# A change to a kernel

A Trainium2 kernel in raw Bass. Each change is traced through the code before it is run; then its result is given, and at the end why.

## The inputs

The reference program's inputs, by name, type and shape:

~~~text
x: float32 [8, 512, 256]
ctx_1024: float32 [8, 512, 256]
L0_attn_Wq: float32 [256, 256]
L0_attn_bq: float32 [256]
L0_attn_Wk: float32 [256, 256]
L0_attn_bk: float32 [256]
L0_attn_Wv: float32 [256, 256]
L0_attn_bv: float32 [256]
L0_attn_Wp: float32 [256, 256]
L0_attn_bp: float32 [256]
L0_xattn_W_Q: float32 [16, 256, 64]
L0_xattn_W_K: float32 [16, 256, 64]
L0_xattn_W_V: float32 [16, 256, 64]
L0_xattn_W_O: float32 [16, 64, 256]
L0_xattn_b_Q: float32 [16, 64]
L0_xattn_b_K: float32 [16, 64]
L0_xattn_b_V: float32 [16, 64]
L0_xattn_b_O: float32 [256]
L0_ffn_Wg: float32 [8, 256]
L0_ffn_W1: float32 [8, 512, 256]
L0_ffn_b1: float32 [8, 512]
L0_ffn_W2: float32 [8, 512, 256]
L0_ffn_b2: float32 [8, 512]
L0_ffn_W3: float32 [8, 256, 512]
L0_ffn_b3: float32 [8, 256]
~~~

## The kernel

This version passes the check below. Parts that the changes do not touch are left out, as marked.

~~~python
from contextlib import ExitStack
import numpy as np
import concourse.bass as bass
from concourse import mybir
F32 = mybir.dt.float32
F32R = mybir.dt.float32r
BF16 = mybir.dt.bfloat16
FP8 = mybir.dt.float8e4
U32 = mybir.dt.uint32
I32 = mybir.dt.int32
ALU = mybir.AluOpType
ACT = mybir.ActivationFunctionType
AX_X = mybir.AxisListType.X
P = 128
NB, SEQ, DIM = 8, 512, 256
TOK = NB * SEQ
TT = SEQ // P
DC = DIM // P
LIN_D = 16
HEADS, HD = 16, 64
PAIRS = HEADS // 2
INNER = HEADS * HD
UNITS = HEADS * TT
ORDER = (3, 0, 2, 1)
NE, FF, TOPK = 8, 512, 2
FC = FF // P
ROWTILES = TOK // P
MOE_TILES = TOK * TOPK // P + NE - 1
LIST_COLS = MOE_TILES + 2
HOT = 8
# ... lines 31 to 41 left out
C_IDENT, C_TRI, C_BLOCK, C_IOTA, C_LANE = 0, P, 2 * P, 3 * P, 4 * P
C_CODE = C_LANE + 8
C_MASK = C_CODE + ROWTILES
C_COLS = C_MASK + SEQ
def constants():
# ... lines 47 to 57 left out
    t[:, C_MASK + SEQ - P:C_MASK + SEQ] = np.where(c > r, FAR, 0.0)
# ... lines 59 to 65 left out
def at(i, per, k):
    return i * per + k
TABLE_OWN = ([(2 * TT * p + 1, "V", p + 1) for p in range(PAIRS - 1)]
             + [(2 * TT * p + n, job, p + 2) for p in range(PAIRS - 2) for n, job in ((3, "K"), (6, "Q"))])
TABLE_FIRST = [(9 if job == ("V", 1) else n, *job) for n, *job in TABLE_OWN for job in [tuple(job)]]
TABLE_TAIL = [(3, "wo", 0), (4, "wo", 1), (6, "wo", 2), (8, "wo", 3), (15, "x2T", 0), (18, "x2T", 1), (21, "gate", 0)]
TABLE_NEXT = [(12, "kv", 0), (13, "kv", 1), (19, "kv", 2), (20, "kv", 3), (23, "q", 0), (26, "q", 1), (28, "vTk", 0),
              (31, "vTkWp", 0), (38, "y", 0), (39, "y", 1), (51, "x1T", 0), (53, "x1T", 1),
              (52, "K", 0), (54, "Q", 0), (57, "V", 0), (59, "K", 1), (62, "Q", 1)]
class Round:
    def __init__(self, i, base, norms, own=True, tail=True, ahead=True):
        self.i, self.base = i, base
        self.own, self.tail, self.ahead = own, tail, ahead
        self.tail_norm, self.ahead_norm = norms, norms + (1 if tail else 0)
        first = own and not tail
        self.table = sorted((TABLE_FIRST if first else TABLE_OWN) * own + TABLE_TAIL * tail + TABLE_NEXT * ahead)
    def number(self, job, k=0):
        return self.base + [(j, n) for _, j, n in self.table if j not in "KQ"].index((job, k))
    def slot(self, u):
        return [(job, k) for s, job, k in self.table if s == u]
def in_bank7(table):
    return sum(job not in "KQ" for _, job, _ in table)
PER_ROUND = in_bank7(TABLE_OWN + TABLE_TAIL + TABLE_NEXT)
# ... lines 89 to 94 stand in the diff
    return Round(0, in_bank7(TABLE_NEXT), 1, tail=False)
def middle_round(i):
    return Round(i, i * PER_ROUND + BEFORE_0, i * 2)
def last_round():
    return Round(NB - 1, (NB - 1) * PER_ROUND + BEFORE_0, 2 * NB - 2, ahead=False)
def epilogue():
    return Round(NB, NB * PER_ROUND - in_bank7(TABLE_TAIL), 2 * NB - 1, own=False, ahead=False)
PRODUCTS = NB * PER_ROUND
PROLOGUE = ([("kv", t) for t in range(TT)] + [("q", 0), ("q", 1), ("vTk", 0), ("vTkWp", 0), ("y", 0), ("y", 1),
                                               ("K", 0), ("x1T", 0), ("x1T", 1), ("Q", 0)])
V0_SLOT = 7
WEIGHT_PARTS = (("K", 0), ("Q", 0), ("V", 0), ("K", 1), ("Q", 1), ("V", 1))
# ... lines 107 to 113 left out
def score_bank(r, u):
    return at(r.i + 1, UNITS, u) % 3
def decoder_kernel(nc, x, xT, cT, Wq, Wk, Wv, Wp, bq, bk, bv, bp, WQ, WK, WV, WO, bQ, bK, bV, bO,
# ... lines 117 to 119 left out
    with ExitStack() as ctx:
        def sb(name, shape, dt=F32):
            return ctx.enter_context(nc.sbuf_tensor(name, shape, dt))
        def sem(name):
            return ctx.enter_context(nc.semaphore(name))
        PS = ctx.enter_context(nc.psum_tensor("PS", [P, 8, 512], F32))
# ... lines 126 to 128 left out
        tri_b = sb("tri_b", [P, P], BF16)
        ones_b = sb("ones_b", [P, P], BF16)
        logits = sb("logits", [P, ROWTILES, NE])
        gates = sb("gates", [P, ROWTILES, TOPK])
        w1H = sb("w1H", [P, NE * DC * FF], F32R)
        with nc.sbuf_tensor("w2H_raw", [P, NE * DC * FF], F32) as w2H_raw:
# ... lines 135 to 149 stand in the diff
            n = int(np.prod(shape)) * (4 if dt in (F32, F32R, U32, I32) else 2 if dt == BF16 else 1) // 4
            a = used[stage]
            used[stage] += n
            assert used[stage] <= ARENA, used
            v = arena[:, a:a + n]
            if dt != F32:
                v = v.bitcast(dt)
            if len(shape) > 1:
                names = "abc"[:len(shape)]
                v = v.rearrange(f"p ({' '.join(names)}) -> p {' '.join(names)}",
                                **dict(zip(names[1:], shape[1:])))
            return v
# ... lines 162 to 164 left out
        bp_b = view(0, DIM)
        bV_b = view(0, INNER)
        xT_s, cT_s = view(0, DC, SEQ), view(0, DC, SEQ)
        xr_s = view(0, TT, DIM)
        kv_s = view(0, TT, 2 * DIM)
        ek_s, rk_s = view(0, DIM), view(0, DIM)
# ... lines 171 to 184 stand in the diff
        stats1, mv1, rstd1 = view(0, TT, 8), view(0, TT, 2), view(0, TT)
        V_s = view(0, 2, TT, P)
        prob = view(0, BUFS, SEQ)
# ... lines 188 to 194 stand in the diff
        magic_w = [prob[:, 4:6], prob[:, 6:8]] + [magic_s] * 4
        w1_raw, w2_raw = view(1, NE * DC * FF), view(1, NE * DC * FF)
        W2_EARLY = (EARLY - NE * DC * FF) // (DC * FF)
        xgT_space = view(1, 4 * DIM)
        w3_sb = view(1, NE * FC * DIM)
        b3_b = view(1, NE * DIM)
        mark = used[1]
# ... lines 202 to 205 left out
        used[1] -= 2 * HOT * P // 2
# ... lines 207 to 210 left out
        before = view(1, ROWTILES, NE)
        etiles, etiles_i = view(1, NE), view(1, NE, dt=I32)
        cum_a, cum_b = view(1, NE), view(1, NE)
        slot = view(1, TOPK, ROWTILES)
# ... lines 215 to 227 left out
        used[1] = mark
        xg = view(1, ROWBUFS, DIM + TOPK)
        b1_t, b2_t = view(1, 2, FF), view(1, 2, FF)
        g_s, v_s = view(1, 2, FF), view(1, 2, FF)
        yo = view(1, 2, DIM)
        used[1] = 0
        xx, oo = view(1, DEPTH, GT, DIM), view(1, STORES, GT, DIM)
        stats4, mv4, rstd4, shift4 = view(1, DEPTH, GT, 8), view(1, DEPTH, GT, 2), view(1, DEPTH, GT), view(1, DEPTH, GT)
        s_const, s_wq, s_wkv, s_bkv = sem("const_in"), sem("wq_in"), sem("wk_wv_in"), sem("bk_bv_in")
        s_wp, s_bias, s_wo = sem("wp_bp_in"), sem("bQ_bK_bV_in"), sem("wo_in")
        s_wraw = [sem(f"raw_weights_in{q}") for q in range(6)]
        s_w1, s_w2, s_w2end, s_w3 = sem("w1_in"), sem("w2_in"), sem("w2_end_in"), sem("w3_b3_in")
        s_b = [sem(f"tile_bias_in{h}") for h in range(2)]
        s_negI = sem("neg_ident")
        s_wOH, s_wOL = sem("wO_rounded"), sem("wO_rest")
        r_w1h, r_w1l, r_w2h, r_w2l = sem("w1_rounded"), sem("w1_rest"), sem("w2_rounded"), sem("w2_rest")
        s_cb, s_wexp, s_wmag, s_wadd, s_wcvt = sem("consts_bf16"), sem("w_exponents"), sem("w_magic"), sem("w_added"), sem("w_rounded")
        s_nbQ, s_wscaled = sem("scaled_bQ"), sem("scaled_WQ")
        s_xT, s_xr, s_cT, s_x2out = sem("xT_in"), sem("x_rows_in"), sem("ctx_in"), sem("x2_out")
# ... lines 247 to 252 stand in the diff
        d_st, d_mv, d_x1, d_xq, d_x2 = sem("ln_stats"), sem("ln_mean_var"), sem("x1_rows"), sem("x1q_rows"), sem("x2_rows_sb")
        d_min, d_inv, d_t, a_z = sem("row_min"), sem("row_inv"), sem("probT1_sb"), sem("Z_rounded")
        g_ca, g_cq, g_res, g_ve, g_rs, g_n, g_res2 = sem("ctx_added"), sem("ctx_rounded"), sem("x_plus_bias"), sem("var_eps"), sem("rstd"), sem("prob_normed"), sem("x1_plus_bias")
        r_d, r_e, r_pre, r_hot, r_list, r_tab = sem("route_dve"), sem("route_exp"), sem("prefix_mm"), sem("hot_ready"), sem("list_mm"), sem("tables_ready")
        r_gap = sem("logit_gap")
        r_lane, r_tile, r_low, r_high = sem("lane_hot"), sem("tile_hot"), sem("code_low"), sem("code_high")
        s_sum, s_gate = sem("sum_rows_set"), sem("gates_out")
        m_in, m_out = [sem(f"tokens_in{h}") for h in range(ROWBUFS)], [sem(f"rows_out{h}") for h in range(2)]
        c_in, s_out = [sem(f"mix_in{h}") for h in range(DEPTH)], [sem(f"out_stored{h}") for h in range(STORES)]
        m_xt, m_xs, m_g, m_v, m_ht, m_o = sem("xgT_mm"), sem("xgT_sb"), sem("g_mm"), sem("v_mm"), sem("hT_mm"), sem("o_mm")
        m_pick = sem("slot_gate_picked")
        p_w2 = sem("w2_rest_mm")
        m_xh, m_gb, m_vb, m_si_, m_h, m_hs, m_yo = sem("xgT_rounded"), sem("g_bias"), sem("v_bias"), sem("silu"), sem("h_sb"), sem("hT_sb"), sem("yo_sb")
        c_sh, c_st, c_mv, c_ve, c_rs, c_o = sem("mix_shift"), sem("mix_stats"), sem("mix_mv"), sem("mix_ve"), sem("mix_rstd"), sem("mix_out")
        s_passed = sem("waits_passed")
# ... lines 268 to 279 left out
        raw_of, rounded_of = dict(K=WK, Q=WQ, V=WV), dict(K=wK, Q=wQ, V=wV)
        @block.sync
        def _(sp):
            def load_transposed(i):
                sp.dma_start(xT_s, xT[:, ds(i * SEQ, SEQ)].rearrange("(c p) t -> p c t", p=P)).then_inc(s_xT, 16)
                sp.dma_start(cT_s, cT[:, ds(i * SEQ, SEQ)].rearrange("(c p) t -> p c t", p=P)).then_inc(s_cT, 16)
            def load_rows(i):
                sp.dma_start(xr_s, x[ds(i * SEQ, SEQ), :].rearrange("(a p) d -> p a d", p=P)).then_inc(s_xr, 16)
            def load_raw(j):
                name, n = WEIGHT_PARTS[j]
                sp.dma_start(raw_w[j], raw_of[name][:, n * SEQ:(n + 1) * SEQ].rearrange("(c p) n -> p c n", p=P)).then_inc(s_wraw[j], 16)
            sp.dma_start(wk, Wk.rearrange("(c p) n -> p c n", p=P)).then_inc(s_wkv, 16)
            sp.dma_start(wv, Wv.rearrange("(c p) n -> p c n", p=P)).then_inc(s_wkv, 16)
            sp.dma_start(xT_s, xT[:, 0:SEQ].rearrange("(c p) t -> p c t", p=P)).then_inc(s_xT, 16)
# ... lines 294 to 298 left out
            sp.dma_start(cst[:, :], consts).then_inc(s_const, 16)
            sp.dma_start(cT_s, cT[:, 0:SEQ].rearrange("(c p) t -> p c t", p=P)).then_inc(s_cT, 16)
            sp.dma_start(wp, Wp.rearrange("(c p) n -> p c n", p=P)).then_inc(s_wp, 16)
            sp.dma_start(bp_b, bp.partition_broadcast(P)).then_inc(s_wp, 16)
            load_rows(0)
            load_raw(1)
            sp.dma_start(bQ_c, bQ.rearrange("(c p) -> p c", p=P), allow_slow_non_contiguous=True).then_inc(s_bias, 16)
            sp.dma_start(bK_c, bK.rearrange("(c p) -> p c", p=P), allow_slow_non_contiguous=True).then_inc(s_bias, 16)
# ... lines 307 to 311 left out
            wait_read(sp, prologue().number("vTk"))
            load_raw(2)
            load_raw(3)
            wait_read(sp, prologue().number("y", 1))
            load_raw(5)
            sp.wait_ge(s_const, 16)
            sp.dma_start(sum_d[TOK:TOK + P, :], cst[:, 0:DIM]).then_inc(s_sum, 16)
            def store_x2(i):
# ... lines 320 to 337 stand in the diff
                             w[a:b].rearrange("e (c p) f -> p e c f", p=P)).then_inc(done, 16)
            load_w(w2_raw, W2T, 0, W2_EARLY, s_w2)
            load_w(w1_raw, W1T, 0, NE, s_w1)
            store_x2(NB - 1)
            wait_read(sp, PRODUCTS - 2)
            wait_read(sp, PRODUCTS - 1)
            sp.wait_ge(s_x2out, 32 * NB)
# ... lines 345 to 351 left out
            for n in range(MOE_TILES):
# ... lines 353 to 355 left out
                sp.dma_start(b1_t[:, n % 2, :], b1[ds(e * FF, FF)].partition_broadcast(P)).then_inc(s_b[n % 2], 16)
                sp.dma_start(b2_t[:, n % 2, :], b2[ds(e * FF, FF)].partition_broadcast(P)).then_inc(s_b[n % 2], 16)
# ... lines 358 to 373 left out
        def _(pe):
            mm = nc.tensor.matmul
            B6 = PS[:, 6, :]
            def q_features(r, m):
                B7 = PS[:, bank_of(r.number("q", m)), :]
                pe.wait_ge(s_xT, at(r.i, 16, 32))
                for k in range(DC):
                    last = mm(B7, wq[:, k, m * P:(m + 1) * P], xT_s[:, k, :], start=k == 0, stop=k == DC - 1)
                return last
            def kv_rows(r, t):
                B7 = PS[:, bank_of(r.number("kv", t)), :]
                pe.wait_ge(s_xT, at(r.i, 16, 32))
                for n, w in enumerate((wk, wv)):
                    for k in range(DC):
                        last = mm(B7[:, n * DIM:(n + 1) * DIM], xT_s[:, k, t * P:(t + 1) * P], w[:, k, :],
                                  start=k == 0, stop=k == DC - 1)
                return last
            def vTk(r):
                B7 = PS[:, bank_of(r.number("vTk")), :]
                pe.wait_ge(d_kf, at(r.i, TT, 2 * TT))
                for g in range(DC):
                    for t in range(TT):
                        last = mm(B7[:, g * P:(g + 1) * P], kv_s[:, t, DIM + g * P:DIM + (g + 1) * P],
                                  kv_s[:, t, g * P:(g + 1) * P], start=t == 0, stop=t == TT - 1)
                return last
            def vTkWp(r):
                B7 = PS[:, bank_of(r.number("vTkWp")), :]
                wait_read(pe, r.number("vTk"))
                for g in range(DC):
                    last = mm(B7[:, g * DIM:(g + 1) * DIM], bd_s[:, g, :], wp[:, g, :], start=True, stop=True)
# ... lines 404 to 419 left out
            def proj_k(r, p):
                if p == 0:
                    pe.wait_ge(g_cq, at(r.i, 1, 2))
                if r.i == 0 and p == PAIRS // 2:
                    pe.wait_ge(s_wcvt, 4)
# ... lines 425 to 427 left out
            def proj_q(r, p):
                if p == 0:
                    wait_read(pe, r.number("x1T", 1))
                if r.i == 0 and p == PAIRS // 2:
                    pe.wait_ge(s_wscaled, 2)
                for k in range(DC):
                    last = mm(B6, wQ[:, k, p * P:(p + 1) * P], x1qT_s[:, k, :], start=k == 0, stop=k == DC - 1)
                return last
            def proj_v(r, p):
                B7 = PS[:, bank_of(r.number("V", p)), :]
                if r.i == -1:
                    pe.wait_ge(s_wcvt, 3)
                if r.i == 0 and p == PAIRS // 2:
                    pe.wait_ge(s_wcvt, 6)
                for t in range(TT):
                    for k in range(DC):
                        last = mm(B7[:, t * P:(t + 1) * P], cq_s[:, k, t * P:(t + 1) * P], wV[:, k, p * P:(p + 1) * P],
                                  start=k == 0, stop=k == DC - 1)
                return last
            def out_rows(r, t):
                B7 = PS[:, bank_of(r.number("wo", t)), :]
                pe.wait_ge(d_z, at(r.i, PAIRS, 0))
                pe.wait_ge(s_wOL, 2)
                pe.wait_ge(s_wo, 16 * 3)
                for p in range(PAIRS):
                    for n, (z_part, w_part) in enumerate(((ZH, wOH), (ZH, wOL), (ZL, wOH))):
                        last = mm(B7[:, 0:DIM], z_part[:, p, t * P:(t + 1) * P], w_part[:, p, :], start=p == 0 and n == 0,
                                  stop=p == PAIRS - 1 and n == 2)
# ... lines 456 to 462 left out
            def gate(r):
                B7 = PS[:, bank_of(r.number("gate")), :]
                wait_read(pe, r.number("x2T", DC - 1))
                for t in range(TT):
                    for k in range(DC):
                        last = mm(B7[:, t * NE:(t + 1) * NE], x2T_s[:, k, t * P:(t + 1) * P], wg[:, k, :],
                                  start=k == 0, stop=k == DC - 1)
                return last
            def product(r, job, k):
                if job in ("K", "Q"):
                    wait_past(pe, d_z, r.i, PAIRS, k - 2 + (PAIRS if k < 2 else 0))
                    wait_past(pe, d_l, r.i, 2 * PAIRS, kq_events(job, k) - 1)
                    (proj_k if job == "K" else proj_q)(r, k).then_inc(p_kq, 1)
# ... lines 476 to 495 left out
                    last = lin_rows(r, k)
                else:
                    last = x1T(r, k)
                last.then_inc(p7, 1)
            def scores(r, u):
                p, t, _ = unit(u)
# ... lines 502 to 516 stand in the diff
                wait_past(pe, (a_t, d_t)[e], r.i, UNITS // 2, u // 2)
                for j in range(t + 1):
                    last = nc.tensor.transpose(PS[:, 4 + e, j * P:(j + 1) * P], prob[:, u % BUFS, j * P:(j + 1) * P], ident)
                last.then_inc(p_t, 1)
            def weighted(r, p):
                pe.wait_ge(a_t, at(r.i, UNITS // 2, TT * (p + 1)))
                pe.wait_ge(d_t, at(r.i, UNITS // 2, TT * (p + 1)))
# ... lines 524 to 528 left out
                wait_past(pe, d_z, r.i, PAIRS, p)
                pe.wait_ge(d_l, at(r.i, 2 * PAIRS, 2 * p + 6 if r.ahead else min(2 * p + 6, 2 * PAIRS) if r.own else 0))
                for j in range(TT):
                    for e in range(2):
                        last = mm(PS[e * HD:(e + 1) * HD, 6, j * P:SEQ], V_s[:, p % 2, j, e * HD:(e + 1) * HD],
                                  PT[2 * (p % 2) + e][:, j, j * P:SEQ], start=j == 0, stop=j == TT - 1)
                last.then_inc(p_z, 1)
            def run(r):
                for u in range(0, UNITS, 2):
                    p, n = divmod(u, 2 * TT)
                    if u + LOOK < UNITS or r.ahead:
                        scores(r, u + LOOK)
                    transposes(r, u)
                    for job, k in r.slot(u):
                        product(r, job, k)
                    if r.i == 0 and u + 1 == V0_SLOT:
                        product(prologue(), "V", 0)
                    transposes(r, u + 1)
                    if n == 0 and (p >= 1 or r.tail):
                        weighted(r, p - 1)
                    for job, k in r.slot(u + 1):
                        product(r, job, k)
            for job, k in PROLOGUE:
# ... lines 552 to 557 left out
                elif (job, k) == ("K", 0):
                    pe.wait_ge(s_wcvt, 1)
                elif (job, k) == ("x1T", 0):
                    pe.wait_ge(s_cb, 3)
                    pe.wait_ge(s_const, 16)
                elif (job, k) == ("Q", 0):
                    pe.wait_ge(s_wscaled, 1)
                product(prologue(), job, k)
            scores(prologue(), UNITS)
            product(prologue(), "K", 1)
            scores(prologue(), UNITS + 2)
            product(prologue(), "Q", 1)
            scores(prologue(), UNITS + 4)
            run(first_round())
            for i in range(1, NB - 1):
                run(middle_round(i))
            run(last_round())
            def w2_rest(e):
                pe.wait_ge(r_w2h, e + 1)
                for n in range(2):
                    half = 2 * e + n
                    part = slice(half * FF, (half + 1) * FF)
                    if half >= 3:
                        pe.wait_ge(r_w2l, half - 2)
                    bank = PS[:, REST_BANKS[half % 3], :]
                    mm(bank, ident, w2_raw[:, part], start=True, stop=False)
                    mm(bank, neg_ident[:, :], w2H[:, part], start=False, stop=True).then_inc(p_w2, 1)
            weighted(epilogue(), -1)
            for _, job, k in epilogue().table:
                if (job, k) == ("x2T", 0):
                    pe.wait_ge(s_negI, 1)
                    pe.wait_ge(d_z, at(NB, PAIRS, 0))
# ... lines 590 to 594 left out
            mm(PS[:, 1, 0:ROWTILES * NE], ones_b[:, :], both_b, start=True, stop=True).then_inc(r_pre, 1)
# ... lines 596 to 614 left out
            def up(e, h, bank, w_high, w_low, done):
                wH, wL = (w[:, ds(e * (DC * FF), DC * FF)] for w in (w_high, w_low))
                for k in range(DC):
                    for n, (x_part, w_part) in enumerate(((xgTH, wH), (xgTH, wL), (xgTL, wH))):
                        last = mm(PS[:, bank + h, :], x_part[:, h, k * P:(k + 1) * P], w_part[:, k * FF:(k + 1) * FF],
# ... lines 620 to 624 left out
            def up_v(e, s, nth, h):
                up(e, h, 3, w2H, w2L, m_v)
# ... lines 627 to 631 left out
            def down(e, s, nth, h, bank_read, value):
# ... lines 633 to 635 left out
                for f in range(FC):
                    last = mm(PS[:, 6, 0:DIM], hT[:, f * P:(f + 1) * P], w_e[:, f * DIM:(f + 1) * DIM],
# ... lines 638 to 665 left out
        def _(act):
            A = nc.scalar.activation
            B6 = PS[:, 6, :]
            def read(r, job, k):
                if job not in ("K", "Q", "x1T", "x2T", "q", "vTkWp"):
                    return
                if job == "q" and k > 0:
                    act.wait_ge(d_qf, at(r.i, DC, DC + k))
                if job == "q" and r.i == 0:
# ... lines 675 to 682 stand in the diff
                if job == "x1T":
                    A(x1qT_s[:, k, :], B7, ACT.Copy).then_inc(x7[r.number(job, k) % 2], 1)
                elif job == "x2T":
                    A(x2T_s[:, k, :], B7, ACT.Copy).then_inc(x7[r.number(job, k) % 2], 1)
                elif job == "vTkWp":
                    A(m_s.rearrange("p a b -> p (a b)"), B7, ACT.Copy).then_inc(x7[r.number(job, k) % 2], 1)
                else:
                    A(q_s[:, k, :], B7, ACT.Exp, bias=bq_c[:, k:k + 1])
                    A(rq_s, B7, ACT.Relu, bias=bq_c[:, k:k + 1]).then_inc(x7[r.number(job, k) % 2], 1)
            def k_exp_relu(r, t):
                wait_read(act, r.number("kv", t))
                wait_past(act, d_kf, r.i, TT, TT + t)
                A(ek_s, kv_s[:, t, 0:DIM], ACT.Exp)
                A(rk_s, kv_s[:, t, 0:DIM], ACT.Relu).then_inc(a_k, 1)
            def exps(r, u):
                n = (unit(u)[1] + 1) * P
                act.wait_ge(d_min, at(r.i, UNITS, u + 1))
                b = u % BUFS
                A(prob[:, b, 0:n], prob[:, b, 0:n], ACT.Exp, bias=smin[:, b:b + 1], scale=-1.0,
                  accum_out=ssum[:, b:b + 1]).then_inc(a_e, 1)
            def wo_high(half):
                part = slice(half * PAIRS // 2, (half + 1) * PAIRS // 2)
                act.wait_ge(s_wo, 16 * 3)
                A(wOH[:, part], wO_raw[:, part], ACT.Copy).then_inc(s_wOH, 1)
            def z_rows(r, p):
                act.wait_ge(p_z, at(r.i, PAIRS, p + 1))
                if p == 0 and r.tail:
                    act.wait_ge(p7, r.number("wo", TT - 1) + 1)
                A(ZH[:, p % PAIRS, :], B6, ACT.Copy).then_inc(a_z, 1)
            def run(r):
                for u in range(UNITS):
                    p, t, e = unit(u)
                    if u % (2 * TT) == 2 and (p >= 1 or r.tail):
                        z_rows(r, p - 1)
                    for job, k in r.slot(u - 1):
                        read(r, job, k)
                    if e == 0:
                        act.wait_ge(p_t, at(r.i, UNITS, u + 1))
                        A(PT[2 * (p % 2)][:, 0:t + 1, t * P:(t + 1) * P],
                          PS[:, 4, 0:(t + 1) * P].rearrange("p (a b) -> p a b", b=P), ACT.Copy).then_inc(a_t, 1)
                    if u + LOOK < UNITS or r.ahead:
                        exps(r, u + LOOK)
                    for job, k in r.slot(u - 2):
                        if job == "kv":
                            k_exp_relu(r, k)
                    if r.i == 0 and u in WO_HIGH:
                        wo_high(WO_HIGH[u])
            act.wait_ge(s_wq, 16 * 2)
            for job, k in PROLOGUE:
                if (job, k) == ("K", 0):
                    act.wait_ge(s_bias, 16 * 3)
                    A(nbQ, bQ_c, ACT.Copy, scale=-1.0 / HD ** 0.5).then_inc(s_nbQ, 1)
                elif (job, k) == ("Q", 0):
                    act.wait_ge(s_nbQ, 1)
                read(prologue(), job, k)
                if job == "kv":
                    k_exp_relu(prologue(), k)
            exps(prologue(), UNITS)
            exps(prologue(), UNITS + 1)
            read(prologue(), "K", 1)
            exps(prologue(), UNITS + 2)
            exps(prologue(), UNITS + 3)
            read(prologue(), "Q", 1)
            exps(prologue(), UNITS + 4)
            exps(prologue(), UNITS + 5)
            run(first_round())
            for i in range(1, NB - 1):
                run(middle_round(i))
            run(last_round())
            z_rows(epilogue(), -1)
            def round_w1(e):
                part = slice(e * DC * FF, (e + 1) * DC * FF)
                A(w1H[:, part], w1_raw[:, part], ACT.Copy).then_inc(r_w1h, 1)
            def round_w2(e):
                part = slice(e * DC * FF, (e + 1) * DC * FF)
                A(w2H[:, part], w2_raw[:, part], ACT.Copy).then_inc(r_w2h, 1)
            def rest_w2(e):
                for half in (2 * e, 2 * e + 1):
                    act.wait_ge(p_w2, half + 1)
                    A(w2L[:, half * FF:(half + 1) * FF], PS[:, REST_BANKS[half % 3], :], ACT.Copy).then_inc(r_w2l, 1)
# ... lines 763 to 775 left out
            A(gates[:, :, 1], gap, ACT.Exp).then_inc(r_e, 1)
# ... lines 777 to 789 left out
            for c in range(ROWTILES * TOPK // HOT):
                low = C_LANE + 2 + c * HOT // ROWTILES
# ... lines 792 to 794 left out
                for m in range(POOL_HOT, HOT):
                    A(code_hot[:, c % 2, m, LIST_COLS:], tile_hot[:, c % 2, m], ACT.Copy, scale=float((c * HOT + m) % ROWTILES))
                A(code_hot[:, c % 2, :, 0:LIST_COLS], tile_hot[:, c % 2], ACT.Copy, scale=cst[:, low:low + 1]).then_inc(r_low, 1)
            for e in range(6, NE):
                rest_w2(e)
            def tokens_high(s, nth, h):
                act.wait_ge(m_xt, at(s, 1, 1))
                A(xgTH[:, h, :], PS[:, 0, 0:DIM], ACT.Copy).then_inc(m_xh, 1)
            def silu(s, nth, h):
                act.wait_ge(m_gb, at(s, 1, 1))
                A(g_s[:, h, :], g_s[:, h, :], ACT.Silu).then_inc(m_si_, 1)
            def hidden(s, nth, h):
                act.wait_ge(m_ht, at(s, 1, 1))
                A(hT[:, :], PS[:, 5, :], ACT.Copy).then_inc(m_hs, 1)
# ... lines 809 to 817 left out
            for i in range(GROUPS):
# ... lines 819 to 821 left out
                for t in range(GT):
                    A(oo[:, i % STORES, t, :], xx[:, i % DEPTH, t, :], ACT.Identity, bias=shift4[:, i % DEPTH, t:t + 1],
                      scale=rstd4[:, i % DEPTH, t:t + 1]).then_inc(c_o, 1)
        @block.vector
        def _(ve):
            V = nc.vector
            def row_stats(t, pre, st, pre_done, value, done_st):
                ve.wait_ge(pre_done, value)
                V.bn_stats(st[:, t, 0:6], pre[:, t, :]).then_inc(done_st, 1)
            def mean_var(t, st, mvt, done_st, value, done_mv):
                wait_alone(ve, done_st, value)
                V.bn_aggr(mvt[:, t, :], st[:, t, 0:6]).then_inc(done_mv, 1)
            B6 = PS[:, 6, :]
            def read(r, job, k):
# ... lines 836 to 845 stand in the diff
                if job == "y":
                    ve.wait_ge(g_res, at(r.i, 1, 2))
                if job == "kv" and r.i == 0:
                    ve.wait_ge(s_wcvt, 4)
                ve.wait_ge(p7, r.number(job, k) + 1)
                B7 = PS[:, bank_of(r.number(job, k)), :]
                if job == "V":
                    V.tensor_tensor(V_s[:, k % 2], B7.rearrange("p (a b) -> p a b", b=P),
                                    bV_b[:, k * P:(k + 1) * P].unsqueeze(1).to_broadcast([P, TT, P]), ALU.add).then_inc(x7[r.number(job, k) % 2], 1)
                elif job == "wo":
                    V.tensor_tensor(x1_s[:, k, :], B7[:, 0:DIM], x1_s[:, k, :], ALU.add).then_inc(x7[r.number(job, k) % 2], 1)
# ... lines 857 to 859 left out
                elif job == "kv":
                    V.tensor_tensor(kv_s[:, k, :], B7, bkv_b, ALU.add).then_inc(x7[r.number(job, k) % 2], 1)
# ... lines 862 to 864 left out
                else:
                    V.tensor_tensor(xr_s[:, 2 * k:2 * k + 2, :], B7.rearrange("p (a b) -> p a b", b=DIM),
                                    xr_s[:, 2 * k:2 * k + 2, :], ALU.add).then_inc(x7[r.number(job, k) % 2], 1)
            def q_feature(r, m):
                wait_read(ve, r.number("q", m))
                V.scalar_tensor_tensor(q_s[:, m, :], q_s[:, m, :], 1.0, rq_s, ALU.min, ALU.add).then_inc(d_qf, 1)
            def k_feature(r, t):
                ve.wait_ge(a_k, at(r.i, TT, TT + t + 1))
                V.scalar_tensor_tensor(kv_s[:, t, 0:DIM], ek_s, 1.0, rk_s, ALU.min, ALU.add).then_inc(d_kf, 1)
# ... lines 874 to 879 stand in the diff
            def lin_stats(r, t):
                row_stats(t, xr_s, stats1, x7[r.number("y", t // 2) % 2], r.number("y", t // 2) // 2 + 1, d_st)
            def lin_mean_var(r):
                for t in range(TT):
                    mean_var(t, stats1, mv1, d_st, at(r.ahead_norm, TT, t + 1), d_mv)
            def x1q_rows(r, half):
                if half == 0:
                    wait_alone(ve, g_rs, at(r.ahead_norm, 1, 1))
                for t in (2 * half, 2 * half + 1):
                    V.tensor_scalar(x1q_s[:, t, :], xr_s[:, t, :], mv1[:, t, 0:1], rstd1[:, t:t + 1], ALU.subtract, ALU.mult,
# ... lines 890 to 895 left out
            def x2_rows(r, half):
                if half == 0:
                    ve.wait_ge(g_rs, at(r.tail_norm, 1, 1))
                for t in (2 * half, 2 * half + 1):
                    V.tensor_scalar(x1_s[:, t, :], x1_s[:, t, :], mv[:, t, 0:1], rstd[:, t:t + 1], ALU.subtract, ALU.mult)\
                     .then_inc(d_x2, 1)
            def x1_rows(r, half):
                if r.tail and half == 0:
                    wait_alone(ve, s_x2out, at(r.i, 32, 0))
                if not r.tail and half == 0:
                    ve.wait_ge(s_wcvt, 5)
                for t in (2 * half, 2 * half + 1):
                    V.tensor_scalar(x1_s[:, t, :], xr_s[:, t, :], mv1[:, t, 0:1], rstd1[:, t:t + 1], ALU.subtract, ALU.mult)\
                     .then_inc(d_x1, 1)
            def row_min(r, u):
                n = (unit(u)[1] + 1) * P
                ve.wait_ge(p_s, at(r.i, UNITS, u + 1))
                b = u % BUFS
                wait_past(ve, p_t, r.i, UNITS, u - BUFS + 1)
                V.tensor_tensor_reduce(prob[:, b, 0:n], PS[:, score_bank(r, u), 0:n], cst[:, C_MASK + SEQ - n:C_MASK + SEQ], 1.0, 3.0 * FAR,
                                       ALU.add, ALU.min, smin[:, b:b + 1]).then_inc(d_min, 1)
            def row_inv(r, u):
                ve.wait_ge(a_e, at(r.i, UNITS, u + 1))
                V.reciprocal(sinv[:, u % BUFS:u % BUFS + 1], ssum[:, u % BUFS:u % BUFS + 1]).then_inc(d_inv, 1)
            def z_rest(r, p):
                ve.wait_ge(a_z, at(r.i, PAIRS, p + 1))
                V.tensor_tensor(ZL[:, p % PAIRS, :], B6, ZH[:, p % PAIRS, :].bitcast(F32), ALU.subtract).then_inc(d_z, 1)
            def run(r):
                for u in range(UNITS):
                    p, t, e = unit(u)
                    if u + LOOK - 2 < UNITS or r.ahead:
                        row_inv(r, u + LOOK - 2)
                    for job, k in r.slot(u - 1):
                        if job not in ("K", "Q"):
                            read(r, job, k)
                    if u % (2 * TT) == 2 and (p >= 1 or r.tail):
                        z_rest(r, p - 1)
                    if u + LOOK < UNITS or r.ahead:
                        row_min(r, u + LOOK)
                    if e == 1:
                        ve.wait_ge(p_t, at(r.i, UNITS, u + 1))
                        V.tensor_copy(PT[2 * (p % 2) + 1][:, 0:t + 1, t * P:(t + 1) * P],
                                      PS[:, 5, 0:(t + 1) * P].rearrange("p (a b) -> p a b", b=P)).then_inc(d_t, 1)
                    for job, k in r.slot(u - 1):
                        if job in ("K", "Q"):
                            read(r, job, k)
                    for job, k in r.slot(u - 2):
# ... lines 943 to 949 left out
                    for job, k in r.slot(u - 3):
                        if job == "kv":
                            k_feature(r, k)
                    if r.tail and u == 11:
                        out_mean_var(r)
                    if r.tail and u in (13, 14):
                        x2_rows(r, u - 13)
                    if r.ahead and u == 33:
                        context_magic(r)
                    if r.ahead and u == 42:
                        lin_mean_var(r)
                    if r.ahead and u in (45, 46):
# ... lines 962 to 964 left out
                    if r.i == 0:
                        if u == V0_SLOT + 1:
                            read(prologue(), "V", 0)
                        if u in ROUND_STEPS:
                            round_weights(*ROUND_STEPS[u])
                        if u in WO_REST:
                            wo_rest(WO_REST[u])
            def round_weights(j, step):
                name, n = WEIGHT_PARTS[j]
                raw, magic = raw_w[j], magic_w[j]
                rounded = rounded_of[name][:, :, n * SEQ:(n + 1) * SEQ]
# ... lines 976 to 981 stand in the diff
                    V.tensor_scalar(magic, magic, 2.0 ** -6, 1.5 * 2.0 ** 20, ALU.max, ALU.mult).then_inc(s_wmag, 1)
                elif step == 2:
                    ve.wait_ge(s_wmag, j + 1)
                    V.tensor_tensor(raw, raw, magic, ALU.add).then_inc(s_wadd, 1)
                elif step == 3:
                    ve.wait_ge(s_wadd, j + 1)
                    V.tensor_tensor(rounded, raw, magic, ALU.subtract).then_inc(s_wcvt, 1)
                else:
                    ve.wait_ge(s_wcvt, j + 1)
                    V.tensor_scalar(rounded, rounded, -1.0 / HD ** 0.5, None, ALU.mult).then_inc(s_wscaled, 1)
            def wo_rest(half):
                part = slice(half * PAIRS // 2, (half + 1) * PAIRS // 2)
                ve.wait_ge(s_wOH, half + 1)
                V.tensor_tensor(wOL[:, part], wO_raw[:, part], wOH[:, part].bitcast(F32), ALU.subtract).then_inc(s_wOL, 1)
            def context_exponents():
                ve.wait_ge(s_cT, 16)
                V.tensor_scalar(qm_s.bitcast(U32), cT_s.bitcast(U32), 0x7F800000, None, ALU.bitwise_and).then_inc(d_ce, 1)
            def context_rounded():
                ve.wait_ge(d_ce, 1)
                V.tensor_scalar(qm_s, qm_s, 2.0 ** -6, 1.5 * 2.0 ** 20, ALU.max, ALU.mult).then_inc(d_cm, 1)
                ve.wait_ge(d_cm, 1)
                V.tensor_tensor(cT_s, cT_s, qm_s, ALU.add).then_inc(g_ca, 1)
                ve.wait_ge(g_ca, 1)
                V.tensor_tensor(cq_s, cT_s, qm_s, ALU.subtract).then_inc(g_cq, 1)
            def x_plus_bias():
                ve.wait_ge(s_xr, 16)
                ve.wait_ge(s_wp, 16 * 2)
                V.tensor_tensor(xr_s, xr_s, bp_b.unsqueeze(1).to_broadcast([P, TT, DIM]), ALU.add).then_inc(g_res, 1)
            r = prologue()
# ... lines 1011 to 1025 left out
            ve.wait_ge(s_const, 16)
# ... lines 1027 to 1049 left out
            read(r, "K", 0)
# ... lines 1051 to 1078 left out
            def w1_rest(e):
                part = slice(e * DC * FF, (e + 1) * DC * FF)
                ve.wait_ge(r_w1h, e + 1)
                V.tensor_tensor(w1L[:, part], w1_raw[:, part], w1H[:, part].bitcast(F32), ALU.subtract).then_inc(r_w1l, 1)
# ... lines 1083 to 1100 left out
            V.tensor_tensor(gap, top[:, :, 1], top[:, :, 0], ALU.subtract).then_inc(r_gap, 1)
# ... lines 1102 to 1106 left out
            V.tensor_tensor(both_b, onehot[:, 0, :], onehot[:, 1, :], ALU.add).then_inc(r_hot, 1)
# ... lines 1108 to 1179 left out
            def pick_gate(s, nth, h):
                ve.wait_ge(m_in[s % ROWBUFS], 16 * (s // ROWBUFS + 1))
                V.tensor_tensor_reduce(choice_sum[:, :], xg[:, s % ROWBUFS, DIM:DIM + TOPK], choice_hot[:, s, :], 1.0, 0.0,
                                       ALU.mult, ALU.add, slot_gate[:, s:s + 1]).then_inc(m_pick, 1)
            def tokens_rest(s, nth, h):
                ve.wait_ge(m_xh, at(s, 1, 1))
                V.tensor_tensor(xgTL[:, h, :], PS[:, 0, 0:DIM], xgTH[:, h, :].bitcast(F32), ALU.subtract).then_inc(m_xs, 1)
            def gate_bias(s, nth, h):
                ve.wait_ge(s_b[h], at(nth, 32, 32))
                ve.wait_ge(m_g, at(s, 1, 1))
                V.tensor_tensor(g_s[:, h, :], PS[:, 1 + h, :], b1_t[:, h, :], ALU.add).then_inc(m_gb, 1)
            def gated(s, nth, h):
                ve.wait_ge(m_v, at(s, 1, 1))
                V.tensor_tensor(v_s[:, h, :], PS[:, 3 + h, :], b2_t[:, h, :], ALU.add).then_inc(m_vb, 1)
# ... lines 1194 to 1234 left out
        def _(po):
            G = nc.gpsimd
            half = cst[:, C_LANE + 4:C_LANE + 8]
            def rsqrt(out_, mvt, ve_sem, n, done):
                G.tensor_scalar(out_, mvt[:, :, 1], EPS, 1.0, ALU.add, ALU.mult).then_inc(ve_sem, 1)
                wait_alone(po, ve_sem, n)
                G.tensor_tensor(out_, out_, half[:, 0:mvt.shape[1]], ALU.pow).then_inc(done, 1)
# ... lines 1242 to 1244 left out
            def quarter(v, n):
                half = SEQ * DC // TT
# ... lines 1247 to 1255 left out
            def context_subtract(r, n):
                if n == 0:
                    po.wait_ge(g_ca, at(r.i, 1, 2))
                    if r.own:
                        po.wait_ge(p7, r.number("V", PAIRS - 1) + 1)
# ... lines 1261 to 1273 left out
            def run(r):
                for u in range(UNITS):
                    n = (unit(u)[1] + 1) * P
                    wait_alone(po, d_inv, at(r.i, UNITS, u + 1))
                    b = u % BUFS
                    G.tensor_scalar(prob[:, b, 0:n], prob[:, b, 0:n], sinv[:, b:b + 1], 1.0, ALU.mult, ALU.mult).then_inc(g_n, 1)
                    if r.tail and u == 14:
                        out_rstd(r)
                    if u in range(26, 30):
                        x1_plus_bias(r, u - 26)
                    if r.ahead and u in range(36, 40):
                        x_plus_bias(r, u - 36)
                    if r.ahead and u in range(40, 44):
                        context_add(r, u - 40)
                    if r.ahead and u == 45:
                        lin_rstd(r)
                    if r.ahead and u in (52, 53):
                        context_subtract(r, 2 * u - 104)
                        context_subtract(r, 2 * u - 103)
            po.wait_ge(s_const, 16)
# ... lines 1294 to 1302 left out
            def scatter(s, nth, h):
# ... lines 1304 to 1306 left out
                G.indirect_dma_start(out=sum_d, out_offset=bass.IndirectOffsetOnAxis(ap=scatter_l[:, s:s + 1], axis=0),
                                     in_=yo[:, h, :], in_offset=None, compute_op=ALU.add).then_inc(m_out[h], 16)
# ... lines 1309 to 1320 left out
            po.wait_ge(s_x2out, 32 * NB)
# ... lines 1322 to 1363 left out
~~~

## The check

Each version is built for the chip and then run in the instruction-level simulator with its race detector on. The run must end, and the outputs must be finite and agree with the reference within bounds. A version can fail by a data race, a semaphore race, a deadlock, NaN or inf, wrong values, a read of memory that it has not written, or a refusal by the build. The simulator fills memory that was never written with NaN and refuses most reads of bytes that still belong to an earlier tile.

## Change 1, to the kernel above

~~~diff
--- before.py
+++ after.py
@@ -89,6 +89,8 @@
 BEFORE_0 = in_bank7(TABLE_NEXT) - in_bank7(TABLE_TAIL)
 def kq_events(job, k):
     return 2 * k + (1 if job == "K" else 2) + (2 * PAIRS if k < 2 else 0)
+def kq_count(r, k):
+    return at(r.i, PAIRS, k + 1 + (PAIRS if k < 2 else 0))
 def prologue():
     return Round(-1, 0, 0, own=False, tail=False)
 def first_round():
@@ -135,15 +137,18 @@
             pass
         w2H = sb("w2H", [P, NE * DC * FF], F32R)
         ZH, ZL = (w1H[:, n * PAIRS * SEQ:(n + 1) * PAIRS * SEQ].rearrange("p (a b) -> p a b", b=SEQ) for n in range(2))
-        QH, QL, KH, KL = (w2H[:, n * 2 * SEQ:(n + 1) * 2 * SEQ].rearrange("p (a b) -> p a b", b=SEQ) for n in range(4))
+        K2, Q2 = (w2H[:, n * 4 * SEQ:(n + 1) * 4 * SEQ].rearrange("p (a e b) -> p a e b", a=2, e=2) for n in range(2))
+        K2_raw, Q2_raw = (w2H_raw[:, n * 4 * SEQ:(n + 1) * 4 * SEQ].rearrange("p (a e b) -> p a e b", a=2, e=2) for n in range(2))
         wOH, wOL = (w2H[:, 8 * SEQ + n * PAIRS * DIM:8 * SEQ + (n + 1) * PAIRS * DIM].rearrange("p (a b) -> p a b", b=DIM)
                     for n in range(2))
         hT = sb("hT", [P, FF])
-        ARENA = 32 * 1024 + 1200
+        KL = hT[:, :].bitcast(F32R)
+        ARENA = 32 * 1024 + 1178
         with nc.sbuf_tensor("arena", [P, ARENA], F32) as arena:
             pass
         w1L, w2L = (sb(name, [P, NE * DC * FF], F32R) for name in ("w1L", "w2L"))
         xgTH, xgTL = (sb(name, [P, 2, DIM], F32R) for name in ("xgTH", "xgTL"))
+        QL = [part[:, :, :].rearrange("p a b -> p (a b)") for part in (xgTH, xgTL)]
         sb("arena_rest", [P, ARENA - 2 * NE * DC * FF - 4 * DIM])
         used = [0, 0]
         def view(stage, *shape, dt=F32):
@@ -171,14 +176,17 @@
         rq_s = view(0, SEQ)
         qm_s = view(0, DC, SEQ)
         bd_s, m_s = view(0, DC, P), view(0, DC, DIM)
-        cq_s, x1qT_s = view(0, DC, SEQ, dt=BF16), view(0, DC, SEQ, dt=BF16)
+        cq_s = view(0, DC, SEQ, dt=BF16)
         EARLY = used[0]
+        q_s = view(0, DC, SEQ)
+        assert used[0] == 2 * NE * DC * FF
+        view(0, 2, SEQ)
+        x1qT_s = view(0, DC, SEQ, dt=BF16)
         x1q_s = view(0, TT, DIM, dt=FP8)
         wg = view(0, DC, NE)
         bq_c = view(0, DC)
         bQ_c, bK_c, nbQ = view(0, PAIRS), view(0, PAIRS), view(0, PAIRS)
         bO_b = view(0, DIM)
-        q_s = view(0, DC, SEQ)
         x2T_s = q_s
         x1_s = view(0, TT, DIM)
         stats, mv, rstd = view(0, TT, 8), view(0, TT, 2), view(0, TT)
@@ -188,7 +196,8 @@
         smin, ssum, sinv = view(0, BUFS), view(0, BUFS), view(0, BUFS)
         PT = [view(0, TT, SEQ) for _ in range(4)]
         wO_raw = w2H_raw[:, 8 * SEQ + PAIRS * DIM:8 * SEQ + 2 * PAIRS * DIM].rearrange("p (a b) -> p a b", b=DIM)
-        magic_s = view(0, DC, SEQ)
+        magic_s = qm_s
+        KH, QH = view(0, SEQ, dt=F32R), view(0, SEQ, dt=F32R)
         kv_flat = kv_s.rearrange("p a b -> p (a b)").rearrange("p (a k b) -> p a k b", a=2, k=DC)
         raw_w = [prob[:, 0:2], prob[:, 2:4], kv_flat[:, 0], kv_flat[:, 1],
                  x1_s.rearrange("p a b -> p (a b)").rearrange("p (k b) -> p k b", k=DC), q_s]
@@ -247,6 +256,7 @@
         p7, x7 = sem("product_mm"), [sem(f"product_read{h}") for h in range(2)]
         d_z = sem("Z_rest")
         p_kq, a_h, d_l = sem("KQ_mm"), sem("KQ_rounded"), sem("KQ_rest")
+        s_k2, s_q2 = sem("K_stacked"), sem("Q_stacked")
         p_s, p_t, p_z = sem("score_mm"), sem("probT_mm"), sem("z_mm")
         a_k, a_e, a_t = sem("k_exp_relu"), sem("exp_done"), sem("probT0_sb")
         d_kf, d_qf, d_ce, d_cm = sem("k_feat"), sem("q_feat"), sem("ctx_exponents"), sem("ctx_magic")
@@ -320,18 +330,40 @@
                 sp.wait_ge(d_x2, at(i, TT, TT))
                 sp.dma_start(x2_d[ds(i * SEQ, SEQ), 0:DIM].rearrange("(a p) d -> p a d", p=P), x1_s).then_inc(s_x2out, 16)
                 sp.dma_start(sum_d[ds(i * SEQ, SEQ), :].rearrange("(a p) d -> p a d", p=P), x1_s).then_inc(s_x2out, 16)
+            def stack(r, job, k):
+                event = at(r.i, 2 * PAIRS, kq_events(job, k))
+                lower, upper = slice(0, HD), slice(HD, P)
+                sp.wait_ge(a_h, event)
+                if job == "K":
+                    sp.dma_start(K2_raw[lower, k % 2, 0, :], KH[lower].bitcast(F32)).then_inc(s_k2, 16)
+                    sp.dma_start(K2_raw[upper, k % 2, 1, :], KH[upper].bitcast(F32)).then_inc(s_k2, 16)
+                    sp.wait_ge(d_l, event)
+                    sp.dma_start(K2_raw[upper, k % 2, 0, :], hT[lower, :]).then_inc(s_k2, 16)
+                    sp.dma_start(K2_raw[lower, k % 2, 1, :], hT[upper, :]).then_inc(s_k2, 16)
+                else:
+                    for e, own in enumerate((lower, upper)):
+                        sp.dma_start(Q2_raw[lower, k % 2, e, :], QH[own].bitcast(F32)).then_inc(s_q2, 16)
+                        sp.dma_start(Q2_raw[upper, k % 2, e, :], QH[own].bitcast(F32)).then_inc(s_q2, 16)
+            def run(r):
+                for u in range(UNITS):
+                    for job, k in r.slot(u):
+                        if job in ("K", "Q"):
+                            stack(r, job, k)
+                    if r.tail and u == 16:
+                        store_x2(r.i - 1)
+                    if r.ahead and u == 31:
+                        sp.wait_ge(g_res2, at(r.i, 1, 1))
+                        load_rows(r.i + 1)
+            for job, k in (("K", 0), ("Q", 0), ("K", 1), ("Q", 1)):
+                stack(prologue(), job, k)
             sp.wait_ge(g_cq, 1)
             load_transposed(1)
-            sp.wait_ge(g_res2, 1)
-            load_rows(1)
-            with sp.Fori(2, NB) as i:
-                sp.wait_ge(s_const, 16)
-                sp.wait_ge(g_cq, i)
-                load_transposed(i)
-                store_x2(i - 2)
-                sp.wait_ge(g_res2, i)
-                load_rows(i)
-            store_x2(NB - 2)
+            run(first_round())
+            for i in range(1, NB - 1):
+                sp.wait_ge(g_cq, i + 1)
+                load_transposed(i + 1)
+                run(middle_round(i))
+            run(last_round())
             wait_read(sp, last_round().number("V", PAIRS - 1))
             def load_w(dst, w, a, b, done):
                 sp.dma_start(dst[:, a * DC * FF:b * DC * FF].rearrange("p (e c f) -> p e c f", e=b - a, c=DC),
@@ -502,15 +534,16 @@
                 n = (t + 1) * P
                 if u % (2 * TT) == 0:
                     pe.wait_ge(d_l, at(r.i, 2 * PAIRS, 2 * p + 2))
+                    pe.wait_ge(s_k2, 64 * at(r.i, PAIRS, p + 1))
+                    pe.wait_ge(s_q2, 64 * at(r.i, PAIRS, p + 1))
                 wait_past(pe, d_min, r.i, UNITS, u - 1)
                 banks = [PS[:, score_bank(r, u + e), :] for e in range(2)]
-                for n_part, (q_part, k_part) in enumerate(((QH, KH), (QH, KL), (QL, KH))):
-                    for e in range(2):
-                        half = slice(e * HD, (e + 1) * HD)
-                        last = mm(banks[e][:, 0:n], q_part[half, p % 2, t * P:(t + 1) * P], k_part[half, p % 2, 0:n],
-                           start=n_part == 0, stop=n_part == 2)
-                        if n_part == 2:
-                            last.then_inc(p_s, 1)
+                for e in range(2):
+                    mm(banks[e][:, 0:n], Q2[:, p % 2, e, t * P:(t + 1) * P], K2[:, p % 2, e, 0:n], start=True, stop=False)
+                for e in range(2):
+                    half = slice(e * HD, (e + 1) * HD)
+                    mm(banks[e][:, 0:n], QL[p % 2][half, t * P:(t + 1) * P], K2[half, p % 2, e, 0:n], start=False, stop=True)\
+                        .then_inc(p_s, 1)
             def transposes(r, u):
                 p, t, e = unit(u)
                 pe.wait_ge(g_n, at(r.i, UNITS, u + 1))
@@ -675,8 +708,12 @@
                     act.wait_ge(s_wcvt, 6)
                 if job in ("K", "Q"):
                     high, bias = (KH, bK_c) if job == "K" else (QH, nbQ)
-                    act.wait_ge(p_kq, at(r.i, 2 * PAIRS, kq_events(job, k)))
-                    A(high[:, k % 2, :], B6, ACT.Identity, bias=bias[:, k:k + 1]).then_inc(a_h, 1)
+                    event = at(r.i, 2 * PAIRS, kq_events(job, k))
+                    if event > 2:
+                        act.wait_ge(d_l, event - 2)
+                        act.wait_ge(s_k2 if job == "K" else s_q2, 64 * (kq_count(r, k) - 1))
+                    act.wait_ge(p_kq, event)
+                    A(high, B6, ACT.Identity, bias=bias[:, k:k + 1]).then_inc(a_h, 1)
                     return
                 act.wait_ge(p7, r.number(job, k) + 1)
                 B7 = PS[:, bank_of(r.number(job, k)), :]
@@ -836,10 +873,11 @@
                 if job not in ("K", "Q", "V", "wo", "gate", "kv", "vTk", "y"):
                     return
                 if job in ("K", "Q"):
-                    high, low, bias = (KH, KL, bK_c) if job == "K" else (QH, QL, nbQ)
+                    high, low, bias = (KH, KL, bK_c) if job == "K" else (QH, QL[k % 2], nbQ)
                     ve.wait_ge(a_h, at(r.i, 2 * PAIRS, kq_events(job, k)))
-                    V.scalar_tensor_tensor(low[:, k % 2, :], B6, bias[:, k:k + 1], high[:, k % 2, :].bitcast(F32),
-                                           ALU.add, ALU.subtract).then_inc(d_l, 1)
+                    if job == "K" and kq_count(r, k) > 1:
+                        ve.wait_ge(s_k2, 64 * (kq_count(r, k) - 1))
+                    V.scalar_tensor_tensor(low, B6, bias[:, k:k + 1], high.bitcast(F32), ALU.add, ALU.subtract).then_inc(d_l, 1)
                     return
                 if job == "wo":
                     ve.wait_ge(g_res2, at(r.i, 1, 0))
@@ -874,6 +912,8 @@
             def context_magic(r):
                 ve.wait_ge(s_cT, at(r.i, 16, 32))
                 wait_past(ve, g_cq, r.i, 1, 1)
+                if r.i == 0:
+                    ve.wait_ge(s_wcvt, len(WEIGHT_PARTS))
                 V.tensor_scalar(qm_s.bitcast(U32), cT_s.bitcast(U32), 0x7F800000, None, ALU.bitwise_and).then_inc(d_ce, 1)
                 ve.wait_ge(d_ce, at(r.i, 1, 2))
                 V.tensor_scalar(qm_s, qm_s, 2.0 ** -6, 1.5 * 2.0 ** 20, ALU.max, ALU.mult).then_inc(d_cm, 1)
@@ -976,6 +1016,8 @@
                 if step == 0:
                     ve.wait_ge(s_wraw[j], 16)
                     wait_past(ve, s_wcvt, j, 1, 0)
+                    if j == 2:
+                        ve.wait_ge(g_cq, 1)
                     V.tensor_scalar(magic.bitcast(U32), raw.bitcast(U32), 0x7F800000, None, ALU.bitwise_and).then_inc(s_wexp, 1)
                 elif step == 1:
                     ve.wait_ge(s_wexp, j + 1)
~~~

### Trace

1. Hunks in order.
- `kq_count(r, k)`: running number of the K or Q event.
- `K2, Q2` on `w2H`, with F32 aliases `K2_raw, Q2_raw`. `KL` is on `hT` and `QL` on `xgTH`/`xgTL`. ARENA becomes 33946 words.
- Stage-0 layout: `q_s` moves up to just after `EARLY`, 1024 words are reserved, and `x1qT_s` goes after them. `magic_s = qm_s`; `KH, QH` are single buffers.
- Semaphores `s_k2`, `s_q2`.
- SP: `stack` (four DMAs per K or Q), `run(r)` in place of the `Fori`.
- PE `scores`: a K=128 matmul plus a K=64 matmul per bank.
- ACT and DVE `read`: new waits and targets.
- `context_magic` waits for `s_wcvt` 6; `round_weights` with j = 2 waits for `g_cq` 1.

2. Space: does `assert used[0] == 2 * NE * DC * FF` hold?
- Visible part of EARLY: bp_b 256, bV_b 1024, xT/cT 2048, xr 1024, kv 2048, ek/rk 512, rq 512, qm 1024, bd 256, m 512, cq 512, total 9728.
- The unprinted weight views would have to hold 5632. wq, wk, wv, wp at 512 each, a 512 kv bias and three bf16 weights of 1024 give exactly 5632. Then EARLY = 15360, and `q_s` ends at 16384.
- Onward: +1024 = 17408, x1qT 512, x1q 256, wg 16, biases 2+24+256 gives 18474. x1 1024, stats 44+44, V_s 1024 gives 20610. prob (8 buffers) 4096, smin/ssum/sinv 24, PT 8192 gives 32922. KH and QH 1024 gives 33946 = 32·1024+1178, which is ARENA exactly.
- Stage 1 lost 22 words of allowance. Its total includes unprinted lines and cannot be formed; the printed MoE part is 32256 + 258·ROWBUFS.

3. Are `xgTH`/`xgTL` free for QL? They follow `w1L, w2L`, so they lie at arena words 16384 to 17408, which `view(0, 2, SEQ)` reserves. Each is 512 words, one [P,512] QL. The stage-1 `xgT_space` has the same place. `W2_EARLY` is (15360−8192)/1024 = 7, so the early w2 load stops below `q_s`, alias of `x2T_s`, still live in the epilogue. `x1qT_s` now lies beyond that load.

4. Score arithmetic.
- For e=0, Q2 holds QH[lower] in both halves; K2 holds KH[lower] below and KL[lower] above. The K=128 product is QH·KH + QH·KL.
- For e=1, K2 upper is KH[upper], lower is `hT[upper]` = KL[upper], and Q2 holds QH[upper] twice.
- The last matmul, `QL[p % 2][half] × K2[half, p % 2, e]`, meets KH in each case: lower for e=0, upper for e=1. All three terms of the old code remain.
- Each bank gets one `start=True` and one accumulation over the same n columns. The Trainium skill's tensor page says matmuls complete in program order. The two half-row tiles write different banks.

5. Operand legality. The DMAs are F32 to F32, so SP needs no cast. ACT and DVE wrote the KH, QH and KL bytes as F32R, so copied bits are already rounded. Each DMA's partitions are a plain dim-0 range of 64. `KH[lower]` is [64,512] and so is `K2_raw[lower, k % 2, 0, :]`. The DVE instruction has one PSUM tensor input, B6, and one SBUF tensor input starting at partition 0. The K2 region is 0 to 2048, Q2 2048 to 4096, and wOH starts at 8·512 = 4096.

6. Event numbers.
- Prologue (i = −1): K0 has event −16+1+16 = 1 and count −8+1+8 = 1; Q0 2, K1 3, Q1 4.
- Round 0: K2 is event 5, count 3. K7 is event 15, count 8; the next round's K0 is 17, count 9.
- Each event adds 4·16 = 64 to its semaphore. Scores of pair p in round i wait for 64·(8i+p+1). The numbers agree, ending at 4096. The Trainium skill does not say what a semaphore's ceiling is.

7. Can increments of two K events mix in `s_k2`? K number c+1 is stacked after `a_h`, which follows ACT's wait `64 * (kq_count(r, k) - 1)`, that is 64c. All earlier DMAs have landed by then. Can PE's wait for pair p be met by a later event? Scores of pair p start at u = 8p−6, before the slot 8p−5 product of K p+1 in PE order. In the prologue, `scores(prologue(), UNITS)` precedes `product(prologue(), "K", 1)`. Only full multiples of 64 are waited for, so the DMA page's warning about partial counts is respected.

8. Single buffers.
- KH: before K c+1 is written, ACT waits `d_l` ≥ event−2 (DVE's read of the old one) and `s_k2` (the copies). QH has the same with `s_q2`.
- hT: DVE waits `s_k2` ≥ 64(c−1), so both hT copies have landed.

9. Does a DMA overwrite K2[k%2] while pair k−2 is being scored?
- K p+2 is in slot 8p+3, handled in the iteration u = 8p+2. The last scores of pair p, 8p+6, were issued at u = 8p.
- Next-round K0 (slot 52): pair 6 ended with unit 54, issued at u = 48. K1 (slot 59): unit 62, issued at u = 56.
- The chain is PE program order, `p_kq`, ACT, `a_h`, SP, DMA. QL follows the same chain through `a_h` to DVE.

10. SP order and deadlock.
- Prologue: stacks K0, Q0, K1, Q1, then `load_transposed(1)`. Those products need no tile 1 data.
- Round 0: at u=31 it waits `g_res2` ≥ 1, raised by Pool around u=26 to 29. K5 and Q5 (slots 27, 30) were already stacked. The next stack is slot 35.
- Round 1: waits `g_cq` ≥ 2, from round 0's u=53, then loads tile 2; kv needs it at slot 12. At u=16, `store_x2(0)` waits `d_x2` ≥ 4, from DVE u=13, 14. Pair 3 scores at u=18 need K3, Q3 of slots 11 and 14, already stacked.
- Last round: stores batch 6 and loads nothing. Batch 7 is stored later by the unchanged line.
- The removed loop's waits (`g_cq`, `g_res2`, `d_x2` inside the store) all reappear. `s_const` was already waited for on SP.

11. `magic_s = qm_s`: does the weight rounding collide with the context?
- j=0 and 1 use prob. j=2 waits `g_cq` 1, set when `context_rounded` has finished with qm_s; later j are chained through `wait_past(ve, s_wcvt, ...)`.
- Could that wait precede its own increment on DVE? The prologue calls are left out. `read(r, "K", 0)` needs PE's K0, which waits for `g_cq` 1, so the context is issued before it. V0, the first user of j=2, is in slot 7 of round 0. The exact place of j=2 is unseen.
- `context_magic` at u=33 waits `s_wcvt` 6. V4 in slot 25 already waits for 6 and DVE reads it at u=26, so all six steps come earlier in DVE order. This wait can be met.

12. Late reuse. hT, xgTH and w2H take MoE data only after the last scores, which waited for every stacking DMA. The chain through the final products covers them.

13. The riskiest new access is the DMA write into the double-buffered K2, closed by PE order with `act.wait_ge(p_kq, event)` and `sp.wait_ge(a_h, event)`. The reused KH is closed by the wait for 64·(count−1). What remains is unseen: the stage-1 total and DVE's prologue order. No printed line leads to a fault, so the version is expected to pass.

Verdict before the run: it passes the check (chance of passing: 82 in 100).

### Result

The version read memory that it had not written, or went out of bounds.

~~~text
RuntimeError: Attempt to read data for sbuf tensor w2H (id: 14) accessed memory that's potentially conflicting with
  - w2H_raw (line 136, 
~~~

## Trying a fix

The message refuses a read through `w2H` of bytes that still belong to `w2H_raw`; the number 136 goes with `w2H_raw`, and the list after it is cut. The two tensors cover the same addresses. The change defines `K2, Q2` on `w2H` but `K2_raw, Q2_raw` on `w2H_raw`. In `stack`, all eight halves are written by DMA through the raw names, so the bytes belong to `w2H_raw`. `scores` then reads them through `Q2` and `K2`, likely first in `scores(prologue(), UNITS)`. The waits on `s_k2` and `s_q2` order the accesses but give no ownership. The repair must write and read through one tensor. The F32 alias has to be a bitcast of `K2` and `Q2`, which keeps the float32 copy on SP. `hT`/`KL`, `QL` and `KH`/`QH` each already use one tensor, and `wO_raw` is written over through `w2H`.

~~~diff
--- before.py
+++ after.py
@@ -139,5 +139,5 @@
         ZH, ZL = (w1H[:, n * PAIRS * SEQ:(n + 1) * PAIRS * SEQ].rearrange("p (a b) -> p a b", b=SEQ) for n in range(2))
         K2, Q2 = (w2H[:, n * 4 * SEQ:(n + 1) * 4 * SEQ].rearrange("p (a e b) -> p a e b", a=2, e=2) for n in range(2))
-        K2_raw, Q2_raw = (w2H_raw[:, n * 4 * SEQ:(n + 1) * 4 * SEQ].rearrange("p (a e b) -> p a e b", a=2, e=2) for n in range(2))
+        K2_raw, Q2_raw = (stacked.bitcast(F32) for stacked in (K2, Q2))
         wOH, wOL = (w2H[:, 8 * SEQ + n * PAIRS * DIM:8 * SEQ + (n + 1) * PAIRS * DIM].rearrange("p (a b) -> p a b", b=DIM)
                     for n in range(2))
~~~

Every stacking DMA now writes through `w2H`, the tensor that `scores` reads, at the same offsets and with no cast. Space, counts and waits stay as they were. The main risk is the build: it may refuse an F32R matmul operand whose tensor is also written as F32, although the copied bits are already rounded. A race further on, hidden so far by the early stop, or the unprinted stage-1 total could also show. Chance of passing: 62 in 100.

The patched version passed the check.

The run confirms that one name for writes and reads of `K2` and `Q2` satisfies the check, and that the feared build refusal of F32 writes into an F32R tensor did not come; the patched version was not run on a chip. Addresses, bytes moved and waits are unchanged, so the patch only quiets the check while the program does the same as before. It gives up no overlap and no part of the change. The printed code shows no other place to mend.

## Why change 1 failed

The deciding rule comes from the message and the stated check: bytes are read under the tensor that wrote them. The passing kernel's `QH, QL, KH, KL` were slices of `w2H`, written and read by that name, which protected these lines before the change.

`w2H` is allocated right after the `with` of `w2H_raw`, of equal shape, has closed, which suggests one address, so on a chip the same bytes would likely arrive and only the checker objects (not run).

The trace in hindsight. Step 1 set the fault down, "with F32 aliases `K2_raw, Q2_raw`", and no later step asked under which tensor the bytes are written and read. Step 5 judged the DMAs by dtype and partitions ("F32 to F32, so SP needs no cast") and the region by offsets alone, assuming that two tensors at one place are interchangeable. The two definitions, set beside the check's sentence on bytes of an earlier tile, would have shown it.

Step 13 named the right access as riskiest, the DMA write into K2, but for the wrong reason: its ordering argument answers a race, not ownership. Its sentence "No printed line leads to a fault" was false, since the printed definitions of `K2` and `K2_raw` and the DMAs in `stack` do. Recounted, the event numbers, the 64 per event, the total of 4096 and the pair order of steps 6 to 10 hold, and the patched version passes with them unchanged. Step 2's 5632 words for unprinted views were inferred; the patched version passes the `assert` on `used[0]`, which bears out the total but not how it is divided.

To carry over. When a change writes a buffer through one SBUF tensor and reads it through another allocated over the same bytes, check which tensor name each write and read carries; a `bitcast` of the reading tensor keeps one name where a separate raw tensor does not.
